# A change to a kernel

A Trainium2 kernel in raw Bass. Each change is traced through the code before it is run; then its result is given, and at the end why.

## The inputs

From the reference program:

~~~python
kernel_name = 'mk_flamingo_gated_d4_seqx_r8_6b1b33'
~~~

The reference program's inputs, by name, type and shape:

~~~text
x: float32 [4, 256, 256]
ctx_2048: float32 [4, 512, 256]
mask_BxS2_ik0: int32 [4, 512]
mask_BxS2_bk0: bool [4, 512]
g_xattn: float32 [4]
g_ffn: float32 [4]
L0_xattn_Wq: float32 [256, 256]
L0_xattn_bq: float32 [256]
L0_xattn_Wk: float32 [256, 256]
L0_xattn_bk: float32 [256]
L0_xattn_Wv: float32 [256, 256]
L0_xattn_bv: float32 [256]
L0_xattn_Wo: float32 [256, 256]
L0_xattn_bo: float32 [256]
L0_xattn_ln_gamma: float32 [256]
L0_xattn_ln_beta: float32 [256]
L0_xattn_residual_scale: float32 []
L0_ffn_gate_w: float32 [8, 256]
L0_ffn_w_gate: float32 [8, 256, 176]
L0_ffn_w_up: float32 [8, 256, 176]
L0_ffn_w_down: float32 [8, 176, 256]
L0_ffn_shgate_w: float32 [256]
L0_ffn_shw_gate: float32 [256, 352]
L0_ffn_shw_up: float32 [256, 352]
L0_ffn_shw_down: float32 [352, 256]
L1_ffn_router_w: float32 [256, 8]
L1_ffn_shared_gate: float32 [256, 256]
L1_ffn_shared_up: float32 [256, 256]
L1_ffn_shared_down: float32 [256, 256]
L1_ffn_w_gate: float32 [8, 256, 128]
L1_ffn_w_up: float32 [8, 256, 128]
L1_ffn_w_down: float32 [8, 128, 256]
L2_xattn_wq: float32 [256, 256]
L2_xattn_bq: float32 [256]
L2_xattn_wkv: float32 [512, 256]
L2_xattn_bkv: float32 [512]
L2_xattn_wp: float32 [256, 256]
L2_xattn_bp: float32 [256]
L2_ffn_up_weight: float32 [1024, 256]
L2_ffn_down_weight: float32 [256, 1024]
L2_ffn_up_scale: float32 [1024]
L2_ffn_down_scale: float32 [256]
L2_ffn_output_scale: float32 [1]
L3_xattn_context_lens: int32 [1]
L3_xattn_Wq: float32 [256, 256]
L3_xattn_bq: float32 [256]
L3_xattn_gq: float32 [256]
L3_xattn_Wk: float32 [256, 256]
L3_xattn_bk: float32 [256]
L3_xattn_gk: float32 [256]
L3_xattn_Wv: float32 [256, 256]
L3_xattn_bv: float32 [256]
L3_xattn_Wk_img: float32 [256, 256]
L3_xattn_bk_img: float32 [256]
L3_xattn_gk_img: float32 [256]
L3_xattn_Wv_img: float32 [256, 256]
L3_xattn_bv_img: float32 [256]
L3_xattn_Wo: float32 [256, 256]
L3_xattn_bo: float32 [256]
L3_ffn_gate_w: float32 [16, 256]
L3_ffn_w1: float32 [16, 352, 256]
L3_ffn_w2: float32 [16, 256, 176]
L3_ffn_shared_w1: float32 [704, 256]
L3_ffn_shared_w2: float32 [256, 352]
~~~

## The kernel

This version passes the check below. Parts that the changes do not touch are left out, as marked.

~~~python
from contextlib import ExitStack
import numpy as np
import concourse.bass as bass
from concourse import mybir
F32 = mybir.dt.float32
F32R = mybir.dt.float32r
I32 = mybir.dt.int32
U8 = mybir.dt.uint8
ACT = mybir.ActivationFunctionType
ALU = mybir.AluOpType
AX = mybir.AxisListType
P = 128
D = 256
KC = D // P
B = 4
# ... lines 16 to 20 left out
NH = 16
# ... lines 22 to 26 left out
HALF = 512
# ... lines 28 to 39 left out
BG, BU, BS, BD, BW = 0, D, 2 * D, 2 * D + P, 3 * D + P
SU, SS, SD, SW = 0, D, D + 1, 2 * D + 1
# ... lines 42 to 50 left out
def hooks(first, *lists):
    return {first + i: list(names) for i, names in enumerate(lists)}
# ... lines 53 to 66 left out
UNITS_OF_BATCH = 2 * NH
# ... lines 68 to 70 left out
HALF_UNITS = UNITS_OF_BATCH // HALVES
# ... lines 72 to 77 left out
PREP = {
    0: [("kt", 0, -30), ("ke", 0, -28.6), ("kt", 1, -28.8), ("ke", 1, -27.3), ("kw", None, -27.2),
        ("ln", None, -34), ("lm", None, -29.4), ("xt", None, -27.4), ("xe", None, -26.2),
        ("q", None, -25.2), ("qe", None, -23.6), ("qw", None, -23.5),
        ("kr", 0, -19), ("qr", 0, -18.8), ("kr", 1, -13), ("qr", 1, -12.8),
        ("v", 0, -16), ("ve", 0, -14.5), ("v", 1, -11), ("ve", 1, -9.5)],
    2: [("kt", 0, -30), ("ke", 0, -28.6), ("kt", 1, -27.5), ("ke", 1, -26.2), ("kw", None, -26),
        ("ln", None, -37), ("lm", None, -34.5), ("xt", None, -33), ("xe", None, -31.8),
        ("q", None, -25.6), ("kk", 2, -24.4), ("tq", None, -23), ("qe", None, -21.8), ("qw", None, -21.6),
        ("kr", 0, -17), ("qr", 0, -16.8), ("kr", 1, -8.5), ("qr", 1, -8.3),
        ("v", 0, 5.2), ("ve", 0, 6.4), ("v", 1, 8.2), ("ve", 1, 9.4)],
    3: [("ln", None, -37), ("lm", None, -35), ("xt", None, -34), ("xe", None, -32.8),
# ... lines 90 to 92 left out
        ("qw", None, -18.4),
# ... lines 94 to 107 left out
SUM_AFTER = {0: 5.6, 2: 2.6, 3: 2.6}
def order(blk):
    peak = blk != 0
    n_units = B * UNITS_OF_BATCH
    lag = LAG if peak else 0
    put = []
    def at(pos, *step):
        put.append((pos, len(put), step))
    for c in range(B):
        r = UNITS_OF_BATCH * c
        if c < 2:
            at(-40 if c == 0 else r - 22, "au", c)
        for name, arg, off in PREP[blk]:
            early_ = off + (FIRST_SHIFT[blk] if c == 1 else 0)
            at(r + early_, name, c, *(() if arg is None else (arg,)))
            if name == "sq":
                at(r + early_ + .6, "ms", c, arg)
        if peak:
            for k in range(UNITS_OF_BATCH):
                at(r + k, "mx", c, k)
            for ph in range(HALVES):
                last = r + HALF_UNITS * (ph + 1) - 1
                at(last + .3, "ng", c, ph)
                at(last + 1.8, "nt", c, ph)
                at(last + 2.3, "ne", c, ph)
                at(last + 2.4, "nw", c, ph)
                at(last + 2.5, "nr", c, ph)
        for u in range(UNITS_OF_BATCH):
            at(r + u + lag + .5, "sc", c, u)
        for part in range(PARTS):
            if not peak:
                at(r + 4 * part + 3 + 1.4, "cl", c, part)
            at(r + 4 * part + 3 + lag + SUM_AFTER[blk], "wg", c, part)
            if part % 2:
                at(r + 4 * part + 3 + lag + SUM_AFTER[blk] + .3, "ev", c, part // 2)
        done = r + UNITS_OF_BATCH - 1 + lag + SUM_AFTER[blk] + 1
        for name, arg, off in FINISH[blk]:
            if c == B - 1:
                off = FINISH_LAST.get(blk, {}).get(name, off)
# ... lines 147 to 152 stand in the diff
                at(done + 7.5 + i, "ft", i)
                at(done + 8.7 + i, "fe", i)
            if blk != 2:
                at(done + 12, "lg")
                for i, off in enumerate((13, 14.5, 16.5)):
                    at(done + off, "ro", i)
                at(done + 19, "ct")
                at(done + 20.4, "ce")
    return [step for _, _, step in sorted(put)]
FILLS_A = ("dt", "wo")
FILLS_B = ("xt", "kt", "q", "kp", "tk", "tq", "v", "nt", "ot")
HI_STEPS = {0: ("xe", "ke", "qe", "oe"), 2: ("ke", "qe"), 3: ("xe", "te", "qe", "oe")}
LO_STEPS = ("xe", "ke", "te", "qe", "oe")
FILLS_F = ("ft", "lg", "ct")
def emptied(blk, fill):
    name, b = (fill + (0,))[0:2]
    rest = fill[2:]
    if name == "ft":
        return "f_lo", b + 1
    if name == "lg":
        return "f_ree", 1
    if name == "ct":
        return "f_ctd", 1
    if name == "xt":
        return "lo_done", ("xe", b)
    if name == "kt":
        return "lo_done", ("ke", b) + rest
    if name == "tk":
        return "lo_done", ("te", b) + rest
# ... lines 182 to 185 left out
    if name == "kp":
        return "kn_done", ("kk", b) + rest
    if name == "ot":
        return "lo_done", ("oe", b)
    if name == "v":
        return "v_done", ("ve", b) + rest
    if name == "nt":
        return "nm_done", ("ne", b) + rest
    if name == "dt":
        return "dt_done", ("dd", b) + rest
# ... lines 196 to 198 left out
class Plan:
    def __init__(self, blk):
        self.blk, self.steps = blk, order(blk)
# ... lines 202 to 205 left out
        for kind, names in raised.items():
            n = 0
            for st in self.steps:
# ... lines 209 to 212 left out
        self.bank, self.before = {}, {}
        for names, banks in ((FILLS_A + ("mx",), RING_A[blk]), (FILLS_B + FILLS_F, RING_B[blk])):
            fills = [st for st in self.steps if st[0] in names]
            for n, st in enumerate(fills):
                self.bank[st] = banks[n % len(banks)]
                if n >= len(banks):
                    kind, by = emptied(blk, fills[n - len(banks)])
                    self.before[st] = (kind, by if isinstance(by, int) else self.count[kind, by])
    def readers(self, step, names):
        last = {}
        for st in self.steps:
            if st == step:
# ... lines 225 to 228 left out
def flamingo(nc, a, out):
    first = -(-nc.sbuf_base // 64) * 64
    top = [0]
    def at(name, offset, shape, dt=F32):
        return nc.alloc_sbuf_tensor_at(name, shape, dt, offset=first + offset)
    def size(shape, dt=F32):
        return int(np.prod(shape[1:])) * (1 if dt == U8 else 4)
    def sb(name, shape, dt=F32):
        offset = top[0]
        top[0] += -(-size(shape, dt) // 32) * 32
        assert first + top[0] <= nc.sbuf_usable_end, name
# ... lines 240 to 258 left out
    PREG = region(24576)
    probs = at("probs", PREG, [P, 3, 2, 4, S])
    ff_raw = at("ff_raw", PREG, [P, 2, BW])
    ff_wh = at("ff_wh", PREG + 2 * BW * 4, [P, 2, BW], F32R)
    ff_wl = at("ff_wl", PREG + 4 * BW * 4, [P, 2, 3 * D], F32R)
# ... lines 264 to 270 left out
    w_raw = at("w_raw", WL, [P, 6, KC, D])
    w2_nat = at("w2_nat", WL + 4 * 2048, [P, 2, KC, D])
    w2_spread = at("w2_spread", WL, [P, 2, D])
    SREG = region(12288)
    kt_st = at("keys_turned", SREG, [P, 2, 2, M], F32R)
    qt_st = at("queries_turned", SREG + 8192, [P, 2, 2, S], F32R)
    rt = SREG + 4096
    rt_l = at("rt_l", rt, [P, T, 16])
    rt_w = at("rt_w", rt + 512, [P, T, 24])
    rt_o = at("rt_o", rt + 1280, [P, T, 24])
    rt_8 = at("rt_8", rt + 2048, [P, T, 8])
    rt_s = at("rt_s", rt + 2304, [P, 4, T])
    rt_c = at("rt_c", rt + 2432, [P, T, 18])
    gate_lo = at("gate_lo", rt + 3264, [P, KC, 16], F32R)
    gate_raw = sb("gate_raw", [P, KC, 16])
    gate_hi = sb("gate_hi", [P, KC, 16], F32R)
    OREG = region(8192)
    o_t = at("o_t", OREG, [P, G, 2 * S])
    xl_second = at("ff_xl_second", OREG, [P, KC, HALF], F32R)
    combine = [at(f"combine{i}", (SREG + 8192, OREG + 4096)[i], [P, HALF], F32R) for i in range(2)]
    ff_tensors = []
    for i in range(2):
        k, q = KREG + 16384 * i, QREG + 16384 * i
        ff_tensors.append({
            "xn": at(f"ff_xn{i}", k, [P, 4, D]),
            "xh": [at(f"ff_xh{i}{h}", k + 4096 * (h + 1), [P, KC, HALF], F32R) for h in range(2)],
# ... lines 297 to 303 stand in the diff
    rows = sb("rows", [P, 4, D])
    xn = sb("xn", [P, QT, D])
    xt_hi = sb("xt_hi", [P, KC, S], F32R)
    xt_lo = sb("xt_lo", [P, KC, S], F32R)
    o_n = sb("o_n", [P, QT, D])
    ot_hi, ot_lo = xt_hi, xt_lo
    o_tmp = sb("o_tmp", [P, D])
    consts = sb("consts", [P, 8])
    is_img, not_img = (consts[:, 4 * i:4 * i + 4] for i in range(2))
    half_rows = sb("half_rows", [P, 2, P], F32R)
    ident_r = sb("ident_r", [P, P], F32R)
    ident = ident_r[:, :].bitcast(F32)
    ident_raw = at("ident_raw", PREG + 22528, [P, P])
    w2_diag = at("w2_diag", KREG + 22528, [P, 4, P])
    nmx = sb("nmx", [P, HALVES, 2, 16])
    nm_hl = sb("nm_hl", [P, HALVES, P], F32R)
    nm_st = sb("nm_st", [64, P], F32R)
    keep_rows = nm_st[0:KT, :].bitcast(F32)
    bias_c = sb("bias_c", [P, 6])
    g_all = sb("g_all", [P, 8])
    stat = sb("stat", [P, 8, 6])
    mv = sb("mv", [P, T, 2])
    ve = sb("ve", [P, T])
    rstd = sb("rstd", [P, T])
    half_neg = sb("half_neg", [P, T])
    rms = sb("rms", [P, 3, 6])
# ... lines 330 to 334 left out
    fscale = sb("fscale", [P, 2])
# ... lines 336 to 340 left out
    sems = {}
# ... lines 342 to 350 left out
    def attention_events(kind, blk):
# ... lines 352 to 354 left out
        return {"xn_done": B, "st_full": UNITS_OF_BATCH * B, "p_exp": UNITS_OF_BATCH * B,
                "p_done": 0 if peak else PARTS * B, "neg_done": HALVES * B if peak else 0, "o_full": PARTS * B,
# ... lines 357 to 362 left out
    ATTENTION_EVENTS = (
        "xn_done a_full b_full hi_done lo_done ss_done kn_done v_done nm_done dt_done wo_done "
        "st_full p_exp p_done mx_full mx_done o_full o_done neg_done on_done pw_in pw_out").split()
    FF_EVENTS = (
        "f_xn f_xt f_hi f_lo f_rt f_cb f_ct f_cth f_ctd f_pin f_pout f_gf f_sd f_uf f_td f_cf f_hm f_hh "
        "f_hr f_dd f_w1h f_w1r f_w2h f_w2r f_acc f_gh f_gl f_re f_ree").split()
# ... lines 369 to 380 left out
    def wait(eng, kind, n):
        if isinstance(n, int) and n <= 0:
# ... lines 383 to 388 left out
    def then(ins, kind):
        ins.then_inc(sems[kind], 1)
    def passes(eng, dst, lhs, rhs, start=True, stop=True, groups=KC):
# ... lines 392 to 408 left out
    def attention(blk):
# ... lines 410 to 413 left out
        steps = plan.steps
# ... lines 415 to 418 left out
        def w(eng, kind, n):
            if kind[:2] == "f_":
                ff_wait(eng, blk, kind, n)
            elif n > 0:
                eng.wait_ge(sems[kind], n + before_attention("pw" if kind[:2] == "pw" else kind, blk))
# ... lines 424 to 439 left out
        def add_bias(eng, dst, mat, m=P, stop=True):
# ... lines 441 to 456 left out
        def pe(eng):
# ... lines 458 to 566 left out
            def scores(c, u):
                n = UNITS_OF_BATCH * c + u
# ... lines 569 to 578 left out
                then(eng.matmul(dst, kst[buf(c)][:, pair, kt * P:(kt + 1) * P], qst[buf(c)][:, :, pair, :],
                                start=True, stop=True, skip_group_check=True), "st_full")
# ... lines 581 to 588 left out
            def weigh(c, part):
# ... lines 590 to 613 left out
                then(last, "o_full")
            if blk:
                wait(eng, "f_acc", ACC_DONE[blk])
            for st in steps:
# ... lines 618 to 654 left out
        def act(eng, between={}):
            if two:
                for v_buf in range(2):
                    eng.activation(values[:, v_buf, 2, 0:NH * VW].rearrange("p (h c) -> p h c", c=VW)[:, :, HD],
                                   is_img[:, 2:3].to_broadcast([P, NH]), ACT.Copy)
            def copy_hi(st, fill, dst, src=None):
                filled(eng, fill)
                then(eng.activation(dst, bank(fill) if src is None else src, ACT.Copy), "hi_done")
# ... lines 663 to 699 left out
            def values_of(st):
# ... lines 701 to 703 left out
                if i == 0:
                    w(eng, "o_full", PARTS * (b - 1))
                def put(slot, kts, scale=1.0):
# ... lines 707 to 709 left out
                    return eng.activation(dst, src, ACT.Copy, scale=scale)
# ... lines 711 to 716 left out
            def maxima_turned(st):
# ... lines 718 to 723 left out
                then(eng.activation(nm_st[0:rows_, :], bank(("nt", b, ph))[0:rows_, 0:P], ACT.Copy), "nm_done")
            def exponentials(c, u):
                n = UNITS_OF_BATCH * c + u
                w(eng, "st_full", n + 1)
# ... lines 728 to 732 left out
                if u % 4 == 0:
                    w(eng, "o_full", n // 4 - 2)
# ... lines 735 to 743 left out
            def evacuate(c, g):
                w(eng, "o_full", PARTS * c + 2 * (g + 1))
# ... lines 746 to 750 left out
                then(eng.activation(o_t[:, g, 0:wd], psum[:, SUM_BANK, 0:wd], ACT.Copy), "o_done")
            for st in steps:
# ... lines 753 to 776 left out
                if st in between:
                    between[st]()
        def pool_root(eng, n, src, dst, width, times=None):
# ... lines 780 to 785 left out
        def pool(eng, between={}):
            def move(dst, src, name):
                eng.dma_start(dst, src).then_inc(sems[name], 16)
            def wait_buffer(b, ph):
                if b > 1:
                    w(eng, "st_full", UNITS_OF_BATCH * (b - 2) + HALF_UNITS * (ph + 1))
# ... lines 792 to 829 left out
            for st in steps:
# ... lines 831 to 851 left out
                if st in between:
                    between[st]()
# ... lines 854 to 856 left out
        def dve(eng, between={}):
# ... lines 858 to 966 left out
            def neg(st):
# ... lines 968 to 972 left out
                hl = nm_hl[:, ph, 0:4 * n].rearrange("p (m hl c) -> p m hl c", m=2, hl=2)
                raw = nmx[:, ph, :, 0:n]
                dl(eng.tensor_copy(hl[:, :, 0, :], raw))
                then(less(hl[:, :, 1, :], raw, hl[:, :, 0, :]), "neg_done")
# ... lines 977 to 1072 left out
            for st in steps:
# ... lines 1074 to 1079 left out
                elif st[0] == "fx":
                    w(eng, "st_full", UNITS_OF_BATCH * (B - 1))
# ... lines 1082 to 1086 left out
                        ff_parts[blk].clear(eng)
                    ff_parts[blk].turned_lo(eng, 0, st[1], plan.bank["ft", st[1]])
                elif st[0] == "ro":
                    ff_parts[blk].route(eng, 0, st[1], plan.bank["lg",])
                elif st[0] == "ce":
                    ff_parts[blk].weights_lo(eng, 0, plan.bank["ct",])
                elif st[0] == "ms":
                    mean_square(st)
                elif st[0] == "kk":
                    normal(st)
                elif st[0] in ("ke", "te"):
                    keys_lo(st)
                elif st[0] == "qe":
                    queries_lo(st)
                elif st[0] == "xe":
                    turned_lo(st, ("xt", st[1]), xt_hi, xt_lo)
                elif st[0] == "oe":
                    turned_lo(st, ("ot", st[1]), ot_hi, ot_lo)
                elif st[0] == "ng":
                    neg(st)
                elif st[0] == "dd":
                    divide(st)
                elif st[0] == "wd":
                    finish(st)
                elif st[0] == "cl":
                    clip(st[1], st[2])
                elif st[0] == "mx":
# ... lines 1114 to 1120 stand in the diff
                w(eng, "lo_done", plan.count["lo_done", ("te" if two else "ke", b, 1)])
                for slot, half in enumerate((1, 0, 1)):
                    move(kd[b, :, slot].rearrange("m r j c -> (r j) m c"), kt_st[:, :, half, :].bitcast(F32), "d_kw")
            def queries_out(b):
                w(eng, "lo_done", plan.count["lo_done", ("qe", b)])
                for slot, half in enumerate((0, 0, 1)):
                    move(qd[b, :, slot].rearrange("m r j c -> (r j) m c"), qt_st[:, :, half, :].bitcast(F32), "d_qw")
            def maxima_out(b, ph):
                w(eng, "nm_done", HALVES * b + ph + 1)
                rows_ = 32 * nparts
                move(nd[b, ph, 0:rows_, :], nm_st[0:rows_, :].bitcast(F32), "d_nw")
            for st in steps:
                if st[0] == "kw":
                    keys_out(st[1])
                elif st[0] == "qw":
# ... lines 1136 to 1141 stand in the diff
    def counts(f, kind):
        n = 2 * TILES[f]
        if kind in ("f_gf", "f_hm", "f_hh", "f_hr", "f_dd", "f_w1h", "f_w2h"):
            return n
        if kind in ("f_xt", "f_hi", "f_lo"):
            return 2 * KC
        if kind in ("f_xn", "f_acc"):
            return T
        if kind in ("f_pin", "f_pout"):
            return 2
        if kind in ("f_d0", "f_d1"):
            return TILES[f]
        if f == 2:
            return 0
        return {"f_sd": n, "f_uf": n, "f_td": n, "f_cf": n, "f_w1r": n, "f_w2r": n, "f_rt": 2, "f_re": 2,
                "f_ree": 2, "f_cb": 2, "f_ct": 2, "f_cth": 2, "f_ctd": 2, "f_gh": 1, "f_gl": 1}[kind]
    def ff_before(f, kind):
        return sum(counts(g, kind) for g in range(f))
    def ff_wait(eng, f, kind, n):
        if isinstance(n, int) and ff_before(f, kind) + n <= 0:
            return
        eng.wait_ge(sems[kind], n + ff_before(f, kind))
    def attention_over(eng, blk, kind):
        eng.wait_ge(sems[kind], before_attention(kind, blk) + attention_events(kind, blk))
    class Part:
        def __init__(self, f):
            self.f, self.sign = f, f == 2
            self.E, self.K = (0, 0) if self.sign else (FFN[f]["E"], FFN[f]["K"])
# ... lines 1170 to 1172 left out
        def w(self, eng, kind, n):
            ff_wait(eng, self.f, kind, n)
# ... lines 1175 to 1200 left out
        def turned_hi(self, eng, h, c, bank):
            self.w(eng, "f_xt", KC * h + c + 1)
            then(eng.activation(self.tensors["xh"][h][:, c, :], psum[:, bank, :], ACT.Copy), "f_hi")
            if h == 0 and c == 1 and not self.sign:
                eng.wait_ge(sems["d_gate"], 16 * (ROUTED.index(self.f) + 1))
                then(eng.activation(gate_hi[:, :, :], gate_raw[:, :, :], ACT.Copy), "f_gh")
        def turned_lo(self, eng, h, c, bank):
# ... lines 1208 to 1210 left out
            if h == 0 and c == 1 and not self.sign:
# ... lines 1212 to 1261 left out
                for t in range(4 * h, 4 * h + 4):
                    last = eng.match_replace(out=rt_o[:, t, :], in_to_replace=rt_8[:, t, :],
                                             in_values=rt_w[:, t, :], imm_value=0.0)
                dl(last)
                ins = eng.tensor_tensor(rt_c[:, ts, 0:E], p_, rt_o[:, ts, 0:E], ALU.subtract)
                if self.f == 0:
                    dl(ins)
                    dl(eng.tensor_reduce(rt_s[:, 1, ts], rt_c[:, ts, 0:E], AX.X, ALU.add))
                    dl(eng.reciprocal(rt_s[:, 2, ts], rt_s[:, 1, ts]))
                    dl(eng.tensor_tensor(rt_c[:, ts, 0:E], rt_c[:, ts, 0:E], spread(2), ALU.mult))
                    dl(eng.tensor_scalar(rt_c[:, ts, E], rt_c[:, ts, E], 1.0, None, ALU.add))
                    ins = eng.reciprocal(rt_c[:, ts, E], rt_c[:, ts, E])
                then(ins, "f_cb")
        def turn_weights(self, eng, h, bank):
            EC = self.EC
            self.w(eng, "f_cb", h + 1)
            for t in range(4):
                last = eng.transpose(psum[0:EC, bank, t * P:(t + 1) * P], rt_c[:, 4 * h + t, 0:EC], ident)
            then(last, "f_ct")
        def weights_hi(self, eng, h, bank):
            self.w(eng, "f_ct", h + 1)
            then(eng.activation(combine[h][0:self.EC, :], psum[0:self.EC, bank, :], ACT.Copy), "f_cth")
        def weights_lo(self, eng, h, bank):
            EC = self.EC
            self.w(eng, "f_cth", h + 1)
            then(eng.tensor_tensor(combine[h][32:32 + EC, :], psum[0:EC, bank, :], combine[h][0:EC, :].bitcast(F32),
                                   ALU.subtract), "f_ctd")
# ... lines 1289 to 1299 stand in the diff
        def steps(step, first, last, hooks=None):
            n = first
            if hooks:
                while n <= min(max(hooks), last):
                    step(n, n % 2, n, n // 2)
                    hooks.get(n, lambda: None)()
                    n += 1
            pairs = (last - n + 1) // 2
            n0 = n
            if pairs > 1:
                with step.eng.Fori(0, pairs) as i:
                    step(i * 2 + n0, n0 % 2, n0, i + n0 // 2)
                    step(i * 2 + (n0 + 1), (n0 + 1) % 2, n0, i + (n0 + 1) // 2)
                n += 2 * pairs
            while n <= last:
                step(n, n % 2, n, n // 2)
                n += 1
        def acc(t):
            return psum[:, t // 2, t % 2 * D:(t % 2 + 1) * D]
        def wcols(base, c0, slot):
            return lambda c: base[:, slot, c0 + c * P:c0 + (c + 1) * P]
        def half_of(some):
            return some // tiles
        def hooked(eng, does):
            def run(names):
                for name in names:
                    if name[0] in does:
# ... lines 1327 to 1333 left out
        def program(eng, body, does):
            hooks = hooked(eng, does)
            step = Step(eng, body)
            early_ = {n: h for n, h in hooks.items() if 2 <= n < tiles}
            early_.setdefault(2, lambda: None)
            steps(step, 2, tiles - 1, early_)
            steps(step, tiles, N - 2, {n: hooks.get(n, lambda: None) for n in range(tiles, tiles + 3)})
            step(N - 1, (N - 1) % 2, N - 1, (N - 1) // 2)
        def pe(eng):
            def gate(n, slot, h):
                w(eng, "f_w1h" if sign else "f_w1r", n + 1)
                w(eng, "f_hm" if sign else "f_sd", n - 1)
                lhs = [wcols(ff_wh, BG, slot)] + ([] if sign else [wcols(ff_wl, BG, slot)])
                xh, xl = ff["xh"][h], ff["xl"][h]
                then(passes(eng, psum[:, 4 + slot, :], lhs, [lambda c: xh[:, c, :], lambda c: xl[:, c, :]]), "f_gf")
            def up(n, slot, h):
                w(eng, "f_td", n)
                lhs = [wcols(ff_wh, BU, slot), wcols(ff_wl, BU, slot)]
                xh, xl = ff["xh"][h], ff["xl"][h]
                then(passes(eng, psum[:, 6, :], lhs, [lambda c: xh[:, c, :], lambda c: xl[:, c, :]]), "f_uf")
            def spread(n, slot, h):
                w(eng, "f_hm", n)
                then(eng.matmul(psum[:, 7, :], ff_wh[:, slot, BS:BS + P], combine[h][:, :], start=True, stop=True),
                     "f_cf")
            def down(n, slot, h, first=False):
                w(eng, "f_w2h" if sign else "f_w2r", n + 1)
                w(eng, "f_hr", n + 1)
                c0 = SD if sign else BD
                rhs = [lambda c: ff_wh[:, slot, c0:c0 + D]]
                if not sign:
                    rhs.append(lambda c: ff_wl[:, slot, 2 * D:3 * D])
                for t in range(4):
                    cols = slice(t * P, (t + 1) * P)
                    last = passes(eng, acc(4 * h + t), [lambda c: ff_hh[:, slot, cols], lambda c: ff_hl[:, slot, cols]],
                                  rhs, start=first and t % 2 == 0, stop=False, groups=1)
# ... lines 1369 to 1376 left out
            if not sign:
                up(0, 0, 0)
            if f != 1:
                attention_over(eng, f, "wo_done")
            gate(1, 1, 0)
            hooks.get(0, lambda: None)()
            if not sign:
                w(eng, "f_ctd", 1)
                spread(0, 0, 0)
                up(1, 1, 0)
                spread(1, 1, 0)
            hooks.get(1, lambda: None)()
            def body(n, slot, some, _):
                h = half_of(some)
                if some == tiles and isinstance(n, int) and n == tiles:
                    w(eng, "f_lo", 2 * KC)
                    w(eng, "f_ctd", 2 if not sign else 0)
                gate(n, slot, h)
                down(n - 2, slot, half_of(some - 2), first=isinstance(n, int) and n in (2, tiles + 2))
                if not sign:
                    up(n, slot, h)
                    spread(n, slot, h)
            program(eng, body, does)
            for n in (N - 2, N - 1):
                down(n, n % 2, 1)
        def loaded(eng, slot, j):
            eng.wait_ge(sems[f"d_fu{slot}"], (j + (ff_before(f, f"f_d{slot}") + 1)) * 16)
        def loaded_down(eng, slot, j):
# ... lines 1405 to 1410 stand in the diff
            def split_up(n, slot, j):
                loaded(eng, slot, j)
# ... lines 1413 to 1429 stand in the diff
                w(eng, "f_hm", n - 1)
                then(eng.activation(ff_s[:, slot, :], psum[:, 4 + slot, :], ACT.Silu), "f_sd")
            does = {"halves": lambda e, h: [part.turned_hi(e, h, c, B1 + c) for c in range(KC)],
                    "route": lambda e, h, p: part.exponentials(e, h, B1) if p == 0 else None,
                    "combine": lambda e, h: part.weights_hi(e, h, B2)}
# ... lines 1435 to 1449 stand in the diff
                    silu(n, slot)
                last = isinstance(n, int) and n == N - 1
                if not last:
                    split_up(n + 1, 1 - slot, j + slot)
                half_hi(n - 1, 1 - slot)
                split_down(n, slot, j)
            program(eng, body, does)
            half_hi(N - 1, (N - 1) % 2)
# ... lines 1458 to 1468 stand in the diff
            if sign:
                for n in sorted(hooks):
                    hooks[n]()
                return
            hooks.get(-1, lambda: None)()
# ... lines 1474 to 1482 stand in the diff
                    lo_up(n + 1, 1 - slot)
                lo_down(n, slot)
            program(eng, body, does)
        def dve(eng):
            def dl(ins):
                link(eng, "dve", ins)
            def gated(n, slot):
                w(eng, "f_sd", n + 1)
                w(eng, "f_uf", n + 1)
                then(eng.tensor_tensor(ff_s[:, slot, :], ff_s[:, slot, :], psum[:, 6, :], ALU.mult), "f_td")
            def weighted(n, slot):
                w(eng, "f_cf", n + 1)
                w(eng, "f_td", n + 1)
                w(eng, "f_hh", n - 1)
                then(eng.tensor_tensor(ff_h[:, slot, :], ff_s[:, slot, :], psum[:, 7, :], ALU.mult), "f_hm")
            def relu(n, slot):
                w(eng, "f_gf", n + 1)
                w(eng, "f_w1h", n + 1)
                w(eng, "f_hr", n - 1)
                then(eng.tensor_scalar(ff_h[:, slot, :], psum[:, 4 + slot, :], fscale[:, slot:slot + 1], 0.0,
                                       ALU.mult, ALU.max), "f_hm")
            def half_lo(n, slot):
                w(eng, "f_hh", n + 1)
                then(eng.tensor_tensor(ff_hl[:, slot, :], ff_h[:, slot, :], ff_hh[:, slot, :].bitcast(F32),
                                       ALU.subtract), "f_hr")
            def add(e, h):
                w(e, "f_dd", tiles * (h + 1))
                for t in range(4 * h, 4 * h + 4):
                    xt_ = x[:, t, :]
                    if sign:
# ... lines 1513 to 1518 left out
                    "statistics": lambda e, h: part.statistics(e, h), "normal": lambda e, h: part.normalize(e, h),
                    "halves": lambda e, h: [part.turned_lo(e, h, c, B1 + c) for c in range(KC)],
                    "route": lambda e, h, p: part.route(e, h, p, B1),
                    "combine": lambda e, h: part.weights_lo(e, h, B2), "add": add}
            hooks = hooked(eng, does)
            hooks.get(-1, lambda: None)()
            hooks.get(0, lambda: None)()
            if sign:
                relu(0, 0)
                relu(1, 1)
                half_lo(0, 0)
            else:
                gated(0, 0)
                weighted(0, 0)
                gated(1, 1)
                half_lo(0, 0)
                weighted(1, 1)
            hooks.get(1, lambda: None)()
            def body(n, slot, some, _):
                half_lo(n - 1, 1 - slot)
                if sign:
                    relu(n, slot)
                else:
                    gated(n, slot)
                    weighted(n, slot)
            program(eng, body, does)
            half_lo(N - 1, (N - 1) % 2)
# ... lines 1546 to 1565 stand in the diff
        eng.wait_ge(sems["f_acc"], T)
        def turn_x(b):
            wait(eng, "c_xn", b + 1)
            wait(eng, "c_lo", b)
            for c in range(KC):
                for qt in range(QT):
                    last = eng.transpose(psum[:, 3, c * S + qt * P:c * S + (qt + 1) * P],
                                         xn[:, qt, c * P:(c + 1) * P], ident)
            then(last, "c_xt")
        def scores(i):
            b, qt = divmod(i, QT)
            wait(eng, "c_lo", b + 1)
            wait(eng, "c_pn", i - 1)
            dst = psum[:, 4 + i % 2, :]
            passes(eng, dst, [lambda c: xt_hi[:, c, qt * P:(qt + 1) * P],
                              lambda c: xt_lo[:, c, qt * P:(qt + 1) * P]],
                   [lambda c: ctx_hi[:, c, b * M:(b + 1) * M], lambda c: ctx_lo[:, c, b * M:(b + 1) * M]],
                   stop=False)
            wait(eng, "c_mr", 1)
            then(eng.matmul(dst, half_rows[:, b % 2, :], mask_row[:, b // 2, :], start=False, stop=True,
                            skip_group_check=True), "c_sf")
        def turn_p(i):
            wait(eng, "c_pn", i + 1)
            wait(eng, "c_tl", i - 1)
            for kt in range(KT):
                last = eng.transpose(psum[:, 6 + i % 2, kt * P:(kt + 1) * P],
                                     pn[:, i % 2, kt * P:(kt + 1) * P], ident)
# ... lines 1593 to 1626 left out
    def memory_act(eng):
        def x_hi(b):
            wait(eng, "c_xt", b + 1)
            then(eng.activation(xt_hi[:, :, :].rearrange("p c t -> p (c t)"), psum[:, 3, :], ACT.Copy), "c_hi")
        def context_hi(b):
# ... lines 1632 to 1635 left out
            then(eng.activation(cn_hi[:, b % 2], cn_raw[:, b % 2], ACT.Copy), "c_cnh")
        x_hi(0)
        context_hi(0)
        for i in range(T + 1):
# ... lines 1640 to 1647 left out
            if i:
                wait(eng, "c_tf", i)
                wait(eng, "c_pv", i - 2)
                then(eng.activation(pt_hi[:, (i - 1) % 2].rearrange("p c t -> p (c t)"),
                                    psum[:, 6 + (i - 1) % 2, :], ACT.Copy), "c_th")
# ... lines 1653 to 1747 left out
    heads0, heads2, heads3 = attention(0), attention(2), attention(3)
    ff = [feed_forward(f) for f in range(4)]
    block = ctx.enter_context(nc.Block())
    @block.sync
    def _(eng):
# ... lines 1753 to 1757 left out
        def context_and_tokens(b):
            load(ct_raw[b][:, :, :], a["ctx_t"][:, :, b * M:(b + 1) * M], f"d_ct{b}")
            load(x[:, QT * b:QT * (b + 1), :], x_rows[b], f"d_x{b}")
        def more():
            spread_row(rows[:, 0, :], a["L0_xattn_ln_gamma"], "d_rows0")
            spread_row(rows[:, 1, :], a["L0_xattn_ln_beta"], "d_rows0")
            spread_row(rows[:, 2, :], a["L2_ffn_down_scale"], "d_down")
            spread_row(rows[:, 3, :], a["L3_xattn_gk"], "d_rows3a")
        load(w_raw[:, WK], a["w0"][:, WK], "d_w01")
        load(ident_raw[:, :], a["ident"], "d_ident")
        load(consts[:, :], a["consts"], "d_ident")
        load(bias_c[:, :], a["bias_cols"], "d_ident")
        load(x[:, 0:QT, :], x_rows[0], "d_x0")
        load(ct_raw[0][:, :, :], a["ctx_t"][:, :, 0:M], "d_ct0")
        load(w_raw[:, WQ], a["w0"][:, WQ], "d_w00")
        context_and_tokens(1)
        load(w_raw[:, WV], a["w0"][:, WV], "d_w02")
        load(keep_rows, a["text_at"], "d_bias")
        eng.wait_ge(sems["z_done"], 1)
        for i, r in enumerate((0, 32, 64, 96)):
            load(bias_raw[r:r + 1, :, :], a["biases"][i // 2:i // 2 + 1, :, :], "d_bias")
        def rest():
            context_and_tokens(2)
            context_and_tokens(3)
            load(w_raw[:, WO], a["w0"][:, WO], "d_w03")
        def rows_of_queries():
            for b in range(B):
# ... lines 1785 to 1795 stand in the diff
        eng.wait_ge(sems["beta_used"], B)
        spread_row(rows[:, 0, :], a["L2_xattn_bq"], "d_rows2")
        spread_row(rows[:, 1, :], a["L2_xattn_bp"], "d_rows2")
        load(w2_nat[:, :, :, :], a["w2_nat"], "d_w2n")
# ... lines 1800 to 1818 stand in the diff
            load(w_raw[:, m], a["w3"][:, m], f"d_w3{m}")
        spread_row(rows[:, 0, :], a["L3_xattn_gk_img"], "d_rows3")
# ... lines 1821 to 1835 stand in the diff
            load(out_rows[t], x[:, t, :], "d_out")
        eng.wait_ge(sems["d_out"], 16 * T)
    @block.gpsimd
    def _(eng):
        eng.memset(half_neg[:, :], -0.5)
        zero_stack(eng, qst[1])
        zero_stack(eng, kst[1])
        def start():
            eng.wait_ge(sems["xn_done"], 1)
            then(eng.memset(bias_raw[:, :, :], 0.0), "z_done")
            for dst, src in ((mask_i[:, :], a["mask_keys"]), (lens_i[:, :], a["lens"].to_broadcast([P, 1])),
                             (g_all[:, :], a["gates"].to_broadcast([P, 8])),
                             (scal[:, 0:1], a["residual_scale"].to_broadcast([P, 1])),
                             (scal[:, 1:2], a["output_scale"].to_broadcast([P, 1]))):
                eng.dma_start(dst, src).then_inc(sems["d_small"], 16)
            link(eng, "pool", eng.memset(values[:, :, :, :], 0.0))
            for buf in range(2):
                one = values[:, buf, 0:4, 0:NH * VW].rearrange("p s (h c) -> p s h c", c=VW)[:, :, :, HD]
                eng.memset(one, 1.0)
            eng.wait_ge(sems["d_ident"], 48)
            for buf in range(2):
                mixed = values[:, buf, 4, 0:NH * VW].rearrange("p (h c) -> p h c", c=VW)[:, :, HD]
                ins = eng.tensor_copy(mixed, not_img[:, 2:3].to_broadcast([P, NH]))
            then(ins, "v_init")
            eng.wait_ge(sems["v_init"], 1)
        heads0[2](eng, {("ln", 0): start})
        def split(m, done):
            link(eng, "pool", eng.tensor_copy(w_hi[:, m], w_raw[:, m]))
            then(eng.tensor_tensor(w_lo[:, m], w_raw[:, m], w_hi[:, m].bitcast(F32), ALU.subtract), done)
# ... lines 1865 to 1871 left out
        ff[0][2](eng, weights2)
# ... lines 1873 to 1875 left out
        ff[1][2](eng)
        heads2[2](eng)
        ff[2][2](eng, weights3)
        heads3[2](eng)
        ff[3][2](eng)
    @block.scalar
    def _(eng):
        def w_part(m):
            eng.wait_ge(sems[f"d_w0{m}"], 16)
            then(eng.activation(w_hi[:, m], w_raw[:, m], ACT.Copy), "w0_h")
        def context(b):
            eng.wait_ge(sems[f"d_ct{b}"], 16)
            then(eng.activation(ctx_hi[:, :, b * M:(b + 1) * M], ct_raw[b][:, :, :], ACT.Copy), "ct_h")
        def values_matrix():
# ... lines 1890 to 1892 left out
            then(eng.activation(bias[:, :, :], bias_raw[:, :, :], ACT.Copy), "bias_h")
# ... lines 1894 to 1905 left out
        heads0[1](eng, {("qe", 0): values_matrix, ("sc", 0, 3): others, ("sc", 0, 7): last})
        ff[0][1](eng)
        memory_act(eng)
        ff[1][1](eng)
        heads2[1](eng)
        ff[2][1](eng)
        heads3[1](eng)
        ff[3][1](eng)
    @block.vector
    def _(eng):
# ... lines 1916 to 1964 left out
        between = {("lm", 0): queries_matrix, ("qe", 0): values_matrix, ("cl", 0, 1): others,
                   ("cl", 0, 2): lambda: w_part(4, WO)}
        eng.wait_ge(sems["d_x0"], 16)
        heads0[3](eng, between)
        ff[0][3](eng)
        memory_dve(eng)
        ff[1][3](eng)
        eng.wait_ge(sems["d_rows2"], 32)
        heads2[3](eng)
        eng.wait_ge(sems["d_down"], 16)
        ff[2][3](eng)
        eng.wait_ge(sems["d_rows3"], 64)
        heads3[3](eng)
        ff[3][3](eng)
    @block.tensor
    def _(eng):
        eng.wait_ge(sems["ones_done"], 6)
        heads0[0](eng)
        ff[0][0](eng)
        memory_pe(eng)
        ff[1][0](eng)
        heads2[0](eng)
        ff[2][0](eng)
        heads3[0](eng)
        ff[3][0](eng)
    ctx.close()
def kernel(**inputs):
# ... lines 1992 to 1996 left out
    def tiles_of(f, gate, up, down):
        n, spec = TILES[f], FFN[f]
        out = np.zeros((n, P, BW), np.float32)
# ... lines 2000 to 2004 left out
        for t in range(n):
# ... lines 2006 to 2008 left out
            out[t, :, BD:BD + D] = down[cols]
# ... lines 2010 to 2060 left out
    arrays["ff0"] = tiles_of(
# ... lines 2062 to 2064 left out
    arrays["ff1"] = tiles_of(
# ... lines 2066 to 2070 left out
    arrays["ff3"] = tiles_of(
# ... lines 2072 to 2075 left out
    arrays["ff2"] = np.concatenate([
# ... lines 2077 to 2089 left out
~~~

## The check

Each version is built for the chip and then run in the instruction-level simulator with its race detector on. The run must end, and the outputs must be finite and agree with the reference within bounds. A version can fail by a data race, a semaphore race, a deadlock, NaN or inf, wrong values, a read of memory that it has not written, or a refusal by the build. The simulator fills memory that was never written with NaN and refuses most reads of bytes that still belong to an earlier tile.

## Change 1, to the kernel above

~~~diff
--- before.py
+++ after.py
@@ -147,6 +147,8 @@
             arg = () if arg is None else arg if isinstance(arg, tuple) else (arg, 0)
             at(done + off, name, c, *arg)
         if c == B - 2:
+            at(done + 3, "fw")
+            at(done + UNITS_OF_BATCH, "fv")
             at(done + 4, "fs")
             at(done + 5.5, "fx")
             for i in range(KC):
@@ -297,7 +299,8 @@
             "xl": [at(f"ff_xl{i}", k + 12288, [P, KC, HALF], F32R), xl_second],
             "s": at(f"ff_s{i}", q, [P, 2, HALF]), "h": at(f"ff_h{i}", q + 4096, [P, 2, HALF]),
             "hh": at(f"ff_hh{i}", q + 8192, [P, 2, HALF], F32R),
-            "hl": at(f"ff_hl{i}", q + 12288, [P, 2, HALF], F32R)})
+            "hl": at(f"ff_hl{i}", q + 12288, [P, 2, HALF], F32R),
+            "first": [at(f"ff_first{i}{n}", q + 8192 + 4096 * n, [P, BW]) for n in range(2)]})
     ct_raw = [at(f"ct_raw{b}", (PREG, OREG)[b // 2] + b % 2 * 4096, [P, KC, M]) for b in range(B)]
     kn = sb("kn", [P, 2, D])
     bias = sb("bias", [P, NB, D], F32R)
@@ -1114,7 +1117,7 @@
                     maxima(st)
                 if st in between:
                     between[st]()
-        def sp(eng, between={}):
+        def sp(eng, first_weights, between={}):
             def move(dst, src, name):
                 eng.dma_start(dst, src).then_inc(sems[name], 16)
             def keys_out(b):
@@ -1136,6 +1139,11 @@
                     queries_out(st[1])
                 elif st[0] == "nw":
                     maxima_out(st[1], st[2])
+                elif st[0] == "fw":
+                    w(eng, "st_full", UNITS_OF_BATCH * (B - 1))
+                    first_weights(eng, 0)
+                elif st[0] == "fv":
+                    first_weights(eng, 2)
                 if st in between:
                     between[st]()
         return pe, act, pool, dve, sp
@@ -1289,11 +1297,16 @@
     ff_parts = [Part(f) for f in range(4)]
     def feed_forward(f):
         part = ff_parts[f]
+        blocks = a[f"ff{f}"]
         sign = f == 2
         tiles = TILES[f]
         N = 2 * tiles
         ff = part.tensors
         ff_s, ff_h, ff_hh, ff_hl = ff["s"], ff["h"], ff["hh"], ff["hl"]
+        def raw(n, slot):
+            if isinstance(n, int) and n < 2:
+                return ff["first"][n]
+            return ff_raw[:, slot, :]
         w = part.w
         at = HOOKS[f]
         B1, B2 = 2, 3
@@ -1405,6 +1418,8 @@
             eng.wait_ge(sems[f"d_fd{slot}"], (j + (ff_before(f, f"f_d{slot}") + 1)) * 16)
         def act(eng):
             def half_hi(n, slot):
+                if isinstance(n, int) and n == 0:
+                    w(eng, "f_w2h" if sign else "f_w2r", 2)
                 w(eng, "f_hm", n + 1)
                 w(eng, "f_dd", n - 1)
                 then(eng.activation(ff_hh[:, slot, :], ff_h[:, slot, :], ACT.Copy), "f_hh")
@@ -1413,17 +1428,17 @@
                 if sign:
                     w(eng, "f_hm", n - 1)
                     w(eng, "f_gf", n - 1)
-                    eng.activation(fscale[:, slot:slot + 1], ff_raw[:, slot, SS:SS + 1], ACT.Copy)
-                    ins = eng.activation(ff_wh[:, slot, SU:SU + D], ff_raw[:, slot, SU:SU + D], ACT.Sign)
+                    eng.activation(fscale[:, slot:slot + 1], raw(n, slot)[:, SS:SS + 1], ACT.Copy)
+                    ins = eng.activation(ff_wh[:, slot, SU:SU + D], raw(n, slot)[:, SU:SU + D], ACT.Sign)
                 else:
                     w(eng, "f_cf", n - 1)
-                    ins = eng.activation(ff_wh[:, slot, 0:BD], ff_raw[:, slot, 0:BD], ACT.Copy)
+                    ins = eng.activation(ff_wh[:, slot, 0:BD], raw(n, slot)[:, 0:BD], ACT.Copy)
                 then(ins, "f_w1h")
             def split_down(n, slot, j):
                 loaded_down(eng, slot, j)
                 w(eng, "f_dd", n - 1)
                 c0 = SD if sign else BD
-                then(eng.activation(ff_wh[:, slot, c0:c0 + D], ff_raw[:, slot, c0:c0 + D],
+                then(eng.activation(ff_wh[:, slot, c0:c0 + D], raw(n, slot)[:, c0:c0 + D],
                                     ACT.Sign if sign else ACT.Copy), "f_w2h")
             def silu(n, slot):
                 w(eng, "f_gf", n + 1)
@@ -1435,15 +1450,15 @@
             hooks = hooked(eng, does)
             split_up(0, 0, 0)
             split_down(0, 0, 0)
+            split_up(1, 1, 0)
+            split_down(1, 1, 0)
             hooks.get(-1, lambda: None)()
-            split_up(1, 1, 0)
             if not sign:
                 silu(0, 0)
                 silu(1, 1)
             hooks.get(0, lambda: None)()
             split_up(2, 0, 1)
             half_hi(0, 0)
-            split_down(1, 1, 0)
             hooks.get(1, lambda: None)()
             def body(n, slot, some, j):
                 if not sign:
@@ -1458,11 +1473,11 @@
         def pool(eng, extra=None):
             def lo_up(n, slot):
                 w(eng, "f_w1h", n + 1)
-                then(eng.tensor_tensor(ff_wl[:, slot, 0:2 * D], ff_raw[:, slot, 0:2 * D],
+                then(eng.tensor_tensor(ff_wl[:, slot, 0:2 * D], raw(n, slot)[:, 0:2 * D],
                                        ff_wh[:, slot, 0:2 * D].bitcast(F32), ALU.subtract), "f_w1r")
             def lo_down(n, slot):
                 w(eng, "f_w2h", n + 1)
-                then(eng.tensor_tensor(ff_wl[:, slot, 2 * D:3 * D], ff_raw[:, slot, BD:BD + D],
+                then(eng.tensor_tensor(ff_wl[:, slot, 2 * D:3 * D], raw(n, slot)[:, BD:BD + D],
                                        ff_wh[:, slot, BD:BD + D].bitcast(F32), ALU.subtract), "f_w2r")
             does = {"statistics": lambda e, h: part.root(e, h), "extra": lambda e, i: extra(i)}
             hooks = hooked(eng, does)
@@ -1474,9 +1489,9 @@
             lo_up(0, 0)
             lo_down(0, 0)
             lo_up(1, 1)
+            lo_down(1, 1)
             hooks.get(0, lambda: None)()
             lo_up(2, 0)
-            lo_down(1, 1)
             hooks.get(1, lambda: None)()
             def body(n, slot, some, _):
                 if not (isinstance(n, int) and n == N - 1):
@@ -1546,20 +1561,22 @@
             add(eng, 1)
             w(eng, "f_acc", T)
         pieces = ((0, SD), (SD, SW)) if sign else ((0, BD), (BD, BW))
-        def load_tile(eng, blocks, n, tile, slot):
+        def load_tile(eng, n, tile, slot):
             for name, free, (c0, c1) in zip("ud", ("f_w1h", "f_w2h") if sign else ("f_w1r", "f_w2r"), pieces):
-                if not isinstance(n, int) or n > 1:
+                if not isinstance(n, int) or n > 3:
                     w(eng, free, n - 1)
-                eng.dma_start(ff_raw[:, slot, c0:c1], blocks[bass.ds(tile, 1), :, c0:c1].rearrange(
+                elif n > 1 and f != 1:
+                    attention_over(eng, f, "o_full")
+                eng.dma_start(raw(n, slot)[:, c0:c1], blocks[bass.ds(tile, 1), :, c0:c1].rearrange(
                     "one p c -> p (one c)")).then_inc(sems[f"d_f{name}{slot}"], 16)
-        def sp_first(eng, blocks):
-            for n in range(2):
-                load_tile(eng, blocks, n, n, n)
-        def sp(eng, blocks):
+        def sp_first(eng, first):
+            for n in range(first, first + 2):
+                load_tile(eng, n, n, n % 2)
+        def sp(eng):
             def load(n, slot, some, _):
-                load_tile(eng, blocks, n, n - tiles * half_of(some), slot)
+                load_tile(eng, n, n - tiles * half_of(some), slot)
             step = Step(eng, load)
-            steps(step, 2, tiles - 1)
+            steps(step, 4, tiles - 1)
             steps(step, tiles, N - 1)
         return pe, act, pool, dve, sp, sp_first
     def memory_pe(eng):
@@ -1785,11 +1802,9 @@
                 src = a["aug_q"].rearrange("r (one c) -> r one c", one=1)
                 load(qd[b, :, 3].rearrange("m r j c -> r m (j c)"), src.to_broadcast([HD, 2, NP * S]), "d_aq")
         load(gate_raw[:, :, :], a["gate0"], "d_gate")
-        heads0[4](eng, {("qw", 0): rest, ("qw", 1): more, ("qw", 3): rows_of_queries})
+        heads0[4](eng, ff[0][5], {("qw", 0): rest, ("qw", 1): more, ("qw", 3): rows_of_queries})
         eng.wait_ge(sems["aug_done"], 1)
         load(kept, keep_rows, "d_kept")
-        attention_over(eng, 0, "o_full")
-        ff[0][5](eng, a["ff0"])
         attention_over(eng, 0, "wo_done")
         for m in (WK, WV):
             load(w_raw[:, m], a["w2"][:, m - 1], "d_w2")
@@ -1800,19 +1815,18 @@
         cn_rows = a["ctx"].rearrange("(b t p) n -> b p t n", p=P, t=KT)
         for b in range(2):
             load(cn_raw[:, b], cn_rows[b], f"d_cn{b}")
-        ff[0][4](eng, a["ff0"])
+        ff[0][4](eng)
         eng.wait_ge(sems["f_acc"], T)
         load(mask_u8[:, :, :], a["mask_row"].to_broadcast([P, B, M]), "d_mask1")
-        ff[1][5](eng, a["ff1"])
+        ff[1][5](eng, 0)
+        ff[1][5](eng, 2)
         ff_wait(eng, 0, "f_gl", 1)
         load(gate_raw[:, :, :], a["gate1"], "d_gate")
         for b in range(2, B):
             eng.wait_ge(sems["c_cnl"], b - 1)
             load(cn_raw[:, b % 2], cn_rows[b], f"d_cn{b % 2}")
-        ff[1][4](eng, a["ff1"])
-        heads2[4](eng)
-        attention_over(eng, 2, "o_full")
-        ff[2][5](eng, a["ff2"])
+        ff[1][4](eng)
+        heads2[4](eng, ff[2][5])
         attention_over(eng, 2, "wo_done")
         eng.wait_ge(sems["bp_used"], B)
         for m in (WK, WKI, WV, WVI, WQ, WO):
@@ -1821,15 +1835,13 @@
         spread_row(rows[:, 1, :], a["L3_xattn_gk"], "d_rows3")
         eng.wait_ge(sems["d_rows3a"], 16)
         load(rows[0:1, 3, :], a["L3_xattn_gk_img"].rearrange("(one n) -> one n", one=1), "d_rows3")
-        ff[2][4](eng, a["ff2"])
+        ff[2][4](eng)
         eng.wait_ge(sems["f_acc"], 3 * T)
         spread_row(rows[:, 2, :], a["L3_xattn_gq"], "d_rows3")
         ff_wait(eng, 1, "f_gl", 1)
         load(gate_raw[:, :, :], a["gate3"], "d_gate")
-        heads3[4](eng)
-        attention_over(eng, 3, "o_full")
-        ff[3][5](eng, a["ff3"])
-        ff[3][4](eng, a["ff3"])
+        heads3[4](eng, ff[3][5])
+        ff[3][4](eng)
         out_rows = out.rearrange("(t p) n -> t p n", p=P)
         for t in range(T):
             eng.wait_ge(sems["f_acc"], 3 * T + t + 1)
~~~

### Trace

1. The diff, hunk by hunk.
- `order`: new steps `"fw"` at done+3 and `"fv"` at done+32, for c == 2.
- `ff_tensors`: new `"first"`, two [P, BW] fp32 tensors at q+8192 and q+12288, over `hh` and `hl`.
- Attention `sp`: takes `first_weights`. `fw` waits for st_full and loads tiles 0 and 1; `fv` loads tiles 2 and 3.
- `feed_forward`: `blocks` and `raw(n, slot)`; n < 2 reads `first[n]`, other n read `ff_raw`.
- `act`: `half_hi(0)` waits for f_w2r (or f_w2h) 2. The splits read `raw`, and `split_down(1, 1, 0)` moves forward.
- `pool`: `lo_up` and `lo_down` read `raw`; `lo_down(1, 1)` moves forward.
- `load_tile`: the free wait starts at n > 3. n = 2, 3 wait for o_full when f != 1. Semaphores stay d_fu{slot} and d_fd{slot}.
- Sync program: o_full waits and old first loads go; ff1 calls `[5]` with 0 and with 2.

2. Sizes. D = 256 and P = 128, so BW = 3·256 + 128 + 256 - 256 has to be read from the tuple: `BG, BU, BS, BD, BW = 0, D, 2 * D, 2 * D + P, 3 * D + P` gives BD = 640 and BW = 896. One `first` tensor is 3584 bytes per partition, inside its 4096. For f = 2, SW sits at 2D+1+…: `SU, SS, SD, SW = 0, D, D + 1, 2 * D + 1` gives 513 columns, which fits too. No new space is allocated.

3. Is `first` free of attention when tiles 0 and 1 arrive? `fw` does `w(eng, "st_full", UNITS_OF_BATCH * (B - 1))`, 96 score units, so batches 0 to 2 have been scored. Batch 3 uses the other query buffer if buffers alternate by two. `fx` uses the same count before it writes the part's other tensors. Which of the two `ff_tensors` each part takes stands in left-out lines 1170 to 1172. The placement agrees with that use; nothing printed contradicts it.

4. Can `hh` or `hl` overwrite `first` early? The first writer of `hh` is `half_hi(0, 0)`, now behind `w(eng, "f_w2h" if sign else "f_w2r", 2)`. For f != 2, f_w2r reaches 2 at Pool's `lo_down(1, 1)`, which follows lo_up(0), lo_down(0) and lo_up(1) on Pool. Each Q7 core takes its share in order, so the count covers those reads. ACT's own reads are covered as well: Pool's `lo_down(1, 1)` waits for f_w2h 2, which ACT raises on `split_down(1, 1)`, the last of those reads. For f = 2 all readers are ACT's and f_w2h 2 covers them. `half_lo(0, 0)` writes `hl` after `w(eng, "f_hh", n + 1)`, so it follows as well. This overlay closes.

5. Does the new wait make a cycle? ACT issues split_up(0), split_down(0), split_up(1), split_down(1), and only later half_hi(0). split_down(1) needs f_dd 0 of this part and tile 1's load. Pool's lo_down(1) needs f_w2h 2, already given by then. half_hi(0) therefore gets its 2. PE's gate(1) needs f_w1r 2 only. No cycle appears.

6. Who now orders `ff_wh`, which lies over `probs` in PREG, against the weighing? Formerly the first loads came after o_full. ACT's last `evacuate` waits `w(eng, "o_full", PARTS * c + 2 * (g + 1))` for the last batch, before feed_forward's `act` begins. With eight parts and g = 3 that is the full count. Pool's `ff_wl` writes follow f_w1h from ACT. `ff_raw`, also in PREG, is first written by n = 2, 3, behind `attention_over(eng, f, "o_full")`. That closes for f = 0, 2, 3; for f = 1 the f_acc wait precedes.

7. Does SP block something it must still issue? In block 0 done for c = 2 is 64 + 31 + 5.6 + 1 = 101.6 with lag 0, so fw is at 104.6 and fv at 133.6. Batch 3's `nw` in the peak blocks ends at 96 + 31 + 2.4 = 129.4, while fv is at 64 + 31 + lag + 2.6 + 1 + 32 = 130.6 + lag or later. All key, query and maxima moves precede the o_full wait. No hang comes from here.

8. The load semaphores. `load_tile` ends in `.then_inc(sems[f"d_f{name}{slot}"], 16)` with slot = n % 2. So tile 0 and tile 2 both add 16 to d_fu0 and to d_fd0; tiles 1 and 3 use d_fu1 and d_fd1. What keeps tile 2's increments away from the wait for tile 0? In the old text n = 2 waited `w(eng, free, n - 1)`, that is f_w1r ≥ 1. Pool raises that after lo_up(0), which follows ACT's read, which follows the wait on d_fu0. Hence tile 0's wait had passed before tile 2 was issued.

9. In the new text that chain is gone for n = 2, 3: `n > 3` is false. For f = 1 the `elif n > 1 and f != 1` is false too. The sync engine runs
`ff[1][5](eng, 0)` and then `ff[1][5](eng, 2)`, eight DMAs in a row: u0, d0 for tile 0, the same for tile 1, then tile 2 on d_fu0 and d_fd0, then tile 3. No wait stands between them.

10. ACT's consumer for tile 0 is `eng.wait_ge(sems[f"d_fu{slot}"], (j + (ff_before(f, f"f_d{slot}") + 1)) * 16)`. With f = 1, j = 0 and base b = TILES[0], it asks for 16·(b + 1). Up to 32 increments are then on their way above 16·b: 16 from tile 0 and 16 from tile 2. The Trainium skill's DMA page states that completion is not FIFO per issuing engine, and that two DMAs in flight on one semaphore let the wait pass before the earlier one has fully landed. So 10 of tile 0 and 6 of tile 2 satisfy it while part of `first[0]` is old. `split_up(0)` then reads bytes that the DMA still writes.

11. Might something order tile 0's landing before tile 2's issue for f = 0, 2, 3? `fv` only waits for o_full, raised by PE's weighing, and weighing never reads `first`. ACT's wait on d_fu0 comes after its own attention steps, so it cannot order the issue on SP. The same mix is possible, though the gap in time is longer. The same holds for d_fd0, d_fu1 and d_fd1.

12. Later trips: n = 4 waits f_w1r 3, meaning tile 2 was read, hence its load wait passed. From n = 4 on each slot again has one load in flight. The fault is limited to the pairs 0/2 and 1/3.

13. Remaining places. `first` for f = 1 is filled while the memory block runs; where that block's tensors lie is in left-out lines, so no claim is made. In `raw`, loop variables inside `Fori` are not ints and start at 2 or above, so `ff_raw` is right. Operands are fp32 SBUF for ACT, Pool and DMA, and the sizes match the old slices.

14. Weighing. The overlay over `hh` and `hl`, the moved splits and the o_full order close. What stays open is that d_fu{slot} and d_fd{slot} now have two unordered loads in flight below one wait, in f = 0 already by fv and most plainly in f = 1. The stale read of `first` is a consequence of that wait being met by the wrong increments. The forecast is a semaphore race, reported on these load semaphores, with a data race on the same bytes as the next likeliest report.

Verdict before the run: it fails with a semaphore race (chance of passing: 9 in 100).

### Result

The version failed with a semaphore race.

~~~text
SemaphoreRace: Activation (I-1857) waits for semaphore $203 d_fu0 >= 16, which can be met by SP (I-211) (incremented it to 16) and also by SP (I-216) (incremented it to 32): on hardware the wait may pass after either.
~~~

## Trying a fix

Steps 8 to 10 found it: ACT's `loaded` wait, d_fu0 >= 16, can be met by SP's I-211, likely tile 0, or I-216, likely tile 2. Tile 2's issue must follow tile 0's landing; d_fd0, d_fu1 and d_fd1 need the same.

~~~diff
--- before.py
+++ after.py
@@ -1566,6 +1566,8 @@
                 if not isinstance(n, int) or n > 3:
                     w(eng, free, n - 1)
-                elif n > 1 and f != 1:
-                    attention_over(eng, f, "o_full")
+                elif n > 1:
+                    eng.wait_ge(sems[f"d_f{name}{slot}"], (ff_before(f, f"f_d{slot}") + 1) * 16)
+                    if f != 1:
+                        attention_over(eng, f, "o_full")
                 eng.dma_start(raw(n, slot)[:, c0:c1], blocks[bass.ds(tile, 1), :, c0:c1].rearrange(
                     "one p c -> p (one c)")).then_inc(sems[f"d_f{name}{slot}"], 16)
~~~

Tile 2's or 3's increments now come after all 16 of tile 0's or 1's on the same semaphore, so ACT's lower wait is met only by the right load. SP waits only for loads it has already issued, so no cycle arises, and no semaphore is added. The remaining risk is a hidden fault in the overlay of `first`, mainly for f = 1, where the memory block's placement is left out. Chance of passing: 73 in 100.

The patched version passed the check.

The run bears out the forecast: the message is gone and no second fault shows, in the `first` overlay at f = 1 either; it was not run on a chip. The patch cures the fault by making SP wait for the first load to land. That gives up having both loads of a slot in flight, while the early issue of tiles 0 and 1 stays. The check reports no such race on another load. The order that the try asks for with "must" is needed only while the two loads share a semaphore; giving the second load of each pair a semaphore of its own, with ACT's wait moved to it, would also do.

## Why change 1 failed

Two loads may share a counting semaphore if the second's increments are ordered after the wait for the first, or after the increments which that wait counts. The Trainium skill's DMA page gives the ground: only the full count shows that the data has landed. Before the change, `if not isinstance(n, int) or n > 1:` gave the first kind of order; the patch supplies the second. A chip could read stale weights, most readily at f = 1, where the loads are back to back (not run).

The trace in hindsight. The forecast before the first run was right, by the right cause. Steps 8 to 11 decided it and hold; step 11 carries the fault to f = 0, where the message reports it. The numbers 896, 513, 101.6, 104.6, 133.6, 129.4 and 130.6 recount correctly.

Step 3 rests on left-out lines and an assumed two-buffer alternation. Step 5 says that `gate(1)` needs f_w1r 2 only: at f = 2 it waits for f_w1h 2 instead, and its second wait asks for the count of the earlier parts; neither makes a cycle. Step 6 takes eight parts from the arithmetic of `order`, since the line for `PARTS` is not printed. Step 13 leaves the memory block's tensors open. The patched version passes with that layout unchanged, so the simulator finds no fault there.

To carry over. When a change lets loads run further ahead, check each load semaphore for two DMAs in flight: the dropped buffer-free wait may also have been what kept the second load's increments from meeting the first load's wait.
